# A change to a kernel

A Trainium2 kernel in raw Bass. Each change is traced through the code before it is run; then its result is given, and at the end why.

## The inputs

The reference program's inputs, by name, type and shape:

~~~text
x: float32 [4, 256, 128]
ctx_768: float32 [4, 512, 96]
L0_xattn_Wq: float32 [128, 512]
L0_xattn_Wk: float32 [96, 512]
L0_xattn_Wv: float32 [96, 512]
L0_xattn_Wo: float32 [512, 128]
L0_xattn_bo: float32 [128]
L0_ffn_w1: float32 [128, 512]
L0_ffn_b1: float32 [512]
L0_ffn_w2: float32 [512, 128]
L0_ffn_b2: float32 [128]
L1_xattn_Wq: float32 [128, 128]
L1_xattn_bq: float32 [128]
L1_xattn_Wk: float32 [96, 128]
L1_xattn_bk: float32 [128]
L1_xattn_Wv: float32 [96, 128]
L1_xattn_bv: float32 [128]
L1_xattn_W1: float32 [128, 256]
L1_xattn_b1: float32 [256]
L1_xattn_W2: float32 [256, 128]
L1_xattn_b2: float32 [128]
L1_ffn_Wg: float32 [128, 8]
L1_ffn_W1: float32 [8, 128, 512]
L1_ffn_W2: float32 [8, 512, 128]
L1_ffn_W3: float32 [8, 128, 512]
~~~

## The kernel

This version passes the check below. Parts that the changes do not touch are left out, as marked.

~~~python
from contextlib import ExitStack
import concourse.bass as bass
from concourse import mybir
ALU = mybir.AluOpType
ACT = mybir.ActivationFunctionType
F32 = mybir.dt.float32
F16 = mybir.dt.float16
AX_X = mybir.AxisListType.X
P = 128
B = 4
S = 256
T = 2
C = 512
CD = 96
KT = C // P
H0, DH0 = 8, 64
H1, DH1 = 16, 8
M0 = H0 * DH0 // P
FF = 4
E = 8
MAGIC = 12582912.0
FIX = 256.0
STEP = 64
BREAK = STEP * MAGIC
EPS = 1e-5
SEL0 = 64
SEL1 = 96
VW = DH1 + 1
PLACES = {
    0: {"max": (1.5, 1.0), "sum": 1.38, "av": (-0.38, 0.96), "f_ln": -0.65, "f_xn": 0.92, "f_xT": 1.2,
        "up0": (1.4, 0.13), "round": 1.57, "floor": 2.0, "nodes": 2.17, "slope": 3.0, "interp": 3.5, "ident": 3.7,
        "down0": 4.26, "q1_ln": 4.45, "q1_xn": 4.74, "q1_xT": 5.3, "q1": 6.29, "k1": 2.03, "bounce": 5.87,
        "sT": 4.02, "oT": (5.14, 0.74), "aT": (5.76, 0.9), "y0": (6.08, 1.12), "v0": (3.6, 1.0),
        "k0": (2.01, 0.41), "q0_ln": -0.27, "q0_xn": 1.32, "q0_xT": 1.04, "q0": (1.92, 0.5), "v1": 5.11,
        "zeros": 3.67, "init": (1.0, 2.0), "rows": 0.84},
    1: {"max": (2.4, 1.01), "av": (0.3, 1.0), "f_ln": 0.18, "f_xn": 1.29, "f_xT": 1.39, "up0": (1.87, 0.4),
        "round": 2.76, "floor": 2.8, "nodes": 3.39, "slope": 4.4, "interp": 5.2, "ident": 5.69, "down0": 5.86,
        "q1_ln": 8.4, "q1_xn": 9.17, "q1_xT": 10.0, "q1": 11, "k1": 9.53, "bounce": 11.61, "sT": 4.1,
        "oT": (4.64, 2.0), "aT": (6.0, 2.0), "y0": (7.3, 2.0), "oT1": (4.52, 0.7), "aT1": 6.54, "h1": 8.28,
        "y1": 9.07, "v1": 5.94, "stage": (0.62, 1.9), "split": (0.6, 1.9), "ex_ln": (11.14, 1.0),
        "ex_xn": (12.57, 1.0), "ex_xT": (12.68, 1.0), "logits": (14.14, 1.0), "route": 16.14, "rows": 2.43},
}
SHIFTED = {
    (0, 'init'): (0.81, 2.0), (0, 'k0'): (3.3, 0.6), (0, 'max'): (3.9, 0.65), (0, 'q0'): (6.4, 0.5),
    (0, 'q0_xT'): 5.8, (0, 'q0_xn'): 5.08, (0, 'rows'): 0.26, (0, 'v0'): (7.61, 0.7), (1, 'av'): (-0.19, 1.0),
    (1, 'k0'): (2.01, 0.61), (1, 'max'): (1.87, 1.0), (1, 'q0'): (1.33, 0.5), (2, 'down0'): 4.35,
    (2, 'f_ln'): 0.02, (2, 'interp'): 3.48, (2, 'q1'): 5.66, (2, 'slope'): 2.71, (2, 'sum'): 2.35,
    (2, 'v0'): (3.6, 1.02), (3, 'av'): (-0.45, 0.96), (3, 'nodes'): 2.58, (3, 'oT'): (5.14, 0.71), (3, 'sT'): 3.68,
    (3, 'v1'): 5.23, (4, 'av'): (0.05, 1.0), (4, 'bounce'): 12.04, (4, 'down0'): 7.55, (4, 'f_ln'): 1.46,
    (4, 'f_xT'): 2.5, (4, 'f_xn'): 2.1, (4, 'floor'): 3.9, (4, 'ident'): 6.9, (4, 'interp'): 6.3,
    (4, 'nodes'): 4.19, (4, 'oT'): (5.0, 1.99), (4, 'round'): 3.55, (4, 'rows'): 2.08, (4, 'slope'): 5.5,
    (4, 'up0'): (2.97, 0.4), (5, 'down0'): 6.46, (5, 'f_xT'): 1.72, (5, 'oT1'): (4.69, 0.7),
    (5, 'split'): (-0.81, 1.9), (5, 'stage'): (0.5, 2.08), (5, 'y1'): 8.94, (6, 'aT1'): 6.21, (6, 'h1'): 7.87,
    (6, 'max'): (2.62, 1.01), (6, 'oT1'): (4.19, 0.7), (6, 'y1'): 8.74, (7, 'ex_ln'): (11.42, 1.0)}
def schedule():
    placed = []
    def put(it, place, *step):
        heads = H0 if it < B else H1
        if place >= heads:
            it, place = it + 1, place - heads
        placed.append((it, place, len(placed), step))
    first = [("init", 0), ("warm", 10), ("ln", "q0", 0), ("split_w", 0), ("cT", 0), ("warm", 6), ("xn", "q0", 0), ("k0", 0, 0), ("warm", 4), ("xT", "q0", 0), ("k0", 0, 1), ("k0", 0, 2), ("k0", 0, 3),
             ("q0", 0, 0), ("q0", 0, 1), ("stack0", 0), ("split_w", 1), ("cT", 1), ("ln", "q0", 1), ("v0", 0, 0), ("v0", 0, 1), ("xn", "q0", 1), ("init", 1),
             ("v0", 0, 2), ("v0", 0, 3), ("cT", 2), ("cT", 3), ("xT", "q0", 1),
             ("max", 0, 0, 0), ("k0", 1, 0), ("max", 0, 0, 1), ("k0", 1, 1), ("max", 0, 0, 2), ("k0", 1, 2), ("max", 0, 0, 3), ("rows", 0, 0, 0)]
    for what in first:
        put(-1, 0, *what)
    for n, h in enumerate(range(4, H0)):
        put(0, 0.5 + 0.6 * n, "max", 0, 0, h)
    put(0, 3.1, "rows", 0, 0, 1)
    put(0, 0.1, "k0", 1, 3)
    for i in range(2):
        put(0, 0.7 + 0.6 * i, "q0", 1, i)
    for it in range(2 * B):
        layer, b = it // B, it % B
        heads = H0 if layer == 0 else H1
        at = PLACES[layer]
        def step(name, *what, n=0):
            place = SHIFTED.get((it, name), at[name])
            put(it, place if not isinstance(place, tuple) else place[0] + n * place[1], *what)
        nxt = (layer, b + 1) if b + 1 < B else (1, 0) if layer == 0 else None
        if nxt:
            put(it, 1.7 if it == 0 else -0.01, "stack0" if nxt[0] == 0 else "stack1", nxt[1])
            for h in range(H0 if nxt[0] == 0 else H1):
                n = h if (nxt[0] == layer) else h / 2
                step("max", "max", *nxt, h, n=n)
                if h % 4 == 3:
                    first_max, distance = SHIFTED.get((it, "max"), at["max"])
                    put(it, first_max + n * distance + SHIFTED.get((it, "rows"), at["rows"]), "rows", *nxt, h // 4)
        for h in range(heads):
            put(it, h, "sc", layer, b, h)
            if layer == 0:
                put(it, h + SHIFTED.get((it, "sum"), at["sum"]), "sum", b, h)
        for g in range(heads // 4):
            first_chunk, distance = SHIFTED.get((it, "av"), at["av"])
            for c in range(4):
                put(it, 4 * g + 4 + first_chunk + c * distance, "av", layer, b, g, c)
        if 1 <= it <= B:
            step("sT", "sT", it - 1)
# ... lines 100 to 153 left out
        for chunk, kind in ((11, "ln"), (13, "xn"), (15, "xT")):
# ... lines 155 to 172 left out
def project1(put, b):
    for i in range(T):
        put("oT1", i, "oT1", b, i)
    put("aT1", 0, "aT1", b)
    put("h1", 0, "h1", b)
    put("y1", 0, "y1", b)
def tokens(put, b, n):
    put("ex_ln", n, "ln", "ex", b)
    put("ex_xn", n, "xn", "ex", b)
    put("ex_xT", n, "xT", "ex", b)
    put("logits", n, "logits", b)
def build(nc, t, out):
    ctx = ExitStack()
    with ctx:
        def sb(name, shape, dt=F32):
            return ctx.enter_context(nc.sbuf_tensor(name, shape, dt))
        def sem(name):
            return ctx.enter_context(nc.semaphore(name))
        def sems(name, n):
            return [sem(f"{name}{i}") for i in range(n)]
        ident = sb("ident", [P, P])
        x_sb = sb("x_sb", [P, B * T, P])
        cT = sb("cT", [CD, 2, B * C], F16)
        wc = sb("wc", [CD, 2, 2 * H0 * DH0 + 2 * P], F16)
        wq0 = sb("wq0", [P, H0 * DH0])
# ... lines 198 to 212 left out
        f1b2 = sb("f1b2", [P, P])
        region = sb("region", [P, 24576], F16)
        kA = region[:, 0:8192].rearrange("p (b h k) -> p b h k", b=2, h=H0)
        kB = region[:, 8192:16384].rearrange("p (b h k) -> p b h k", b=2, h=H0)
        qA = region[:, 16384:20480].rearrange("p (b h k) -> p b h k", b=2, h=H0)
        qB = region[:, 20480:24576].rearrange("p (b h k) -> p b h k", b=2, h=H0)
        ew = [region[:, 8192 * i:8192 * (i + 1)].rearrange("p (s e n) -> p s e n", s=2, e=E) for i in range(3)]
        kS = sb("kS", [P, 2, H1, C], F16)
        qS = sb("qS", [P, 2, H1, S], F16)
        kx = sb("kx", [P, 2, M0, C], F16)
        qx = sb("qx", [P, 2, M0, S], F16)
        v0 = sb("v0", [P, 2, KT, H0 * DH0])
        VR = VW * H1 + 32 - VW
        v1 = v0[:, 0, :, :].rearrange("p k n -> p (k n)")[:, 0:2 * KT * VR].rearrange("p (b k n) -> p b k n", b=2, k=KT)
        stage = v0[:, 1, 0:2, :]
        probs = sb("probs", [P, 8, KT * S])
        raw = probs[:, 0:2, :].rearrange("p a b -> p (a b)")[:, 0:B * KT * CD].rearrange("p (c d) -> p c d", d=CD)
        wc_in = probs[0:CD, 2:4, :].rearrange("p a b -> p (a b)")[:, 0:2 * H0 * DH0 + 2 * P]
        xn = sb("xn", [P, 2, T, P])
        xT = sb("xT", [P, 2, S])
        xh = qS[:, 0, 0:8, :].rearrange("p h n -> p (h n)").rearrange("p (s n) -> p s n", s=2)
        cmp_ = kS[:, 0, 0:4, :].rearrange("p h n -> p (h n)").bitcast(F32).rearrange("p (s t e f) -> p s t e f", s=2, t=B * T, e=E)
        mx = sb("mx", [P, 2, T, H1])
        stats = sb("stats", [P, T, 6])
        meanvar = sb("meanvar", [P, 2, T, 2])
        veps = sb("veps", [P, 2, T])
        rstd = sb("rstd", [P, 2, T])
        mhalf = sb("mhalf", [P, T])
        euler = sb("euler", [P, 1])
        ones = sb("ones", [P, 32])
        node_bias = sb("node_bias", [P, 2])
        osb = sb("osb", [P, 4, S])
        ssb = sb("ssb", [P, 2, S])
        rden = sb("rden", [P, T, H1])
        a0 = sb("a0", [P, M0 * P])
        aT = sb("aT", [P, M0 * P])
        ytmp = sb("ytmp", [P, T, P])
        lg = kS[:, 0, 4:6, :].rearrange("p h n -> p (h n)").bitcast(F32).rearrange("p (i t e) -> p i t e", i=8, t=B * T)
        gs = sb("gs", [P, 4, B * T])
        tri = sb("tri", [P, E, E])
        comb = sb("comb", [P, B * T, E])
        fixed = [v.rearrange("p (i n) -> p i n", n=FF * S) for v in (
            kS[:, 1, :, :].rearrange("p h n -> p (h n)").bitcast(F32), region[:, 16384:24576].bitcast(F32))]
        warm_in = qx[:, 0, 0:2, :].rearrange("p m n -> p (m n)")
        psums = sb("psums", [P, 4, S])
        mrow = sb("mrow", [4, S], F16)
        sg = probs[:, 0, :].rearrange("p (a b) -> p a b", a=2)
        hp = probs[:, 1, :].rearrange("p (a b) -> p a b", a=2)
        hh = probs[:, 2:6, :].bitcast(F16).rearrange("p (b s) (f n) -> p b s f n", b=2, f=FF)
        p_sc = ctx.enter_context(nc.psum_tensor("p_sc", [P, 2, 512], F32))
        p_o = ctx.enter_context(nc.psum_tensor("p_o", [P, 2, 512], F32))
        p_misc = ctx.enter_context(nc.psum_tensor("p_misc", [P, 4, 512], F32))
        dk = nc.dram_tensor("k_scratch", (B, P, 2, C), F16).ap()
        dq = nc.dram_tensor("q_scratch", (B, P, 2, S), F16).ap()
        ld_x, ld_c = sems("ld_x", 2), sems("ld_c", 2)
# ... lines 268 to 275 left out
        misc_free = sems("misc_free", 4)
        ln_var, ln_rstd, ln_xn = sem("ln_var"), sem("ln_rstd"), sem("ln_xn")
        k_hi, q_hi = sem("k_hi"), sem("q_hi")
        k_stacked, q_stacked = sem("k_stacked"), sem("q_stacked")
# ... lines 280 to 290 left out
        order = schedule()
        norms = [tuple(at) for kind, *at in order if kind == "ln"]
        misc = {}
        ring = {"short": False, 0: 0, 1: 0, 2: 0, 3: 0}
        def misc_take(pe, key):
            bank = len(misc) % 4 if not ring["short"] else 2 + len(misc) % 2
            ring[bank] += 1
            use = ring[bank]
            if use > 1:
                pe.wait_ge(misc_free[bank], use - 1)
            misc[key] = (bank, use)
            return p_misc[:, bank, :], misc_full[bank]
        def misc_wait(eng, key):
            bank, use = misc[key]
            eng.wait_ge(misc_full[bank], use)
            return p_misc[:, bank, :], misc_free[bank]
        def misc_done(eng, key):
            bank, use = misc[key]
            eng.wait_ge(misc_free[bank], use)
        block = ctx.enter_context(nc.Block())
        def head_number(layer, b, h):
            return b * H0 + h if layer == 0 else B * H0 + b * H1 + h
        def group_number(layer, b, g):
            return b * 2 + g if layer == 0 else B * 2 + b * 4 + g
        @block.tensor
        def _(pe):
            def transposes(key, parts):
                ps, full = misc_take(pe, key)
                at = 0
                for src in parts:
                    k, m = src.shape
                    last = pe.transpose(ps[0:m, at:at + k], src, ident[0:k, 0:k])
                    at += k
                last.then_inc(full, 1)
            def context(b):
                if b < 2:
                    pe.wait_ge(ld_c[b], 16)
                if b == 0:
                    pe.wait_ge(const_pe, 1)
                transposes(("cT", b), [raw[:, b * KT + i, :] for i in range(KT)])
            def warm(n):
                pe.wait_ge(warm_set, 1)
                for _ in range(n):
                    pe.matmul(p_o[:, 1, :], warm_in[:, 0:P], warm_in, start=True, stop=True)
            def keys0(b, m):
                if b == 0 and m == 0:
                    pe.wait_ge(wc_split, 1)
                if m == 0:
                    misc_done(pe, ("cT", b))
                ps, full = misc_take(pe, ("k0", b, m))
                for i, (ws, cs) in enumerate(((0, 0), (1, 0), (0, 1))):
                    last = pe.matmul(ps, wc[:, ws, m * P:(m + 1) * P], cT[:, cs, b * C:(b + 1) * C], start=(i == 0), stop=(i == 2))
                last.then_inc(full, 1)
            def values0(b, kt):
                if b == 0 and kt == 0:
                    pe.wait_ge(wc_split, 2)
                ps, full = misc_take(pe, ("v0", b, kt))
                for i, (cs, ws) in enumerate(((0, 0), (0, 1), (1, 0))):
                    last = pe.matmul(ps, cT[:, cs, b * C + kt * P:b * C + (kt + 1) * P], wc[:, ws, H0 * DH0:2 * H0 * DH0],
                                     start=(i == 0), stop=(i == 2))
                last.then_inc(full, 1)
            def xt(kind, b):
                n = norms.index((kind, b))
                pe.wait_ge(ln_xn, n + 1)
                transposes(("xT", kind, b), [xn[:, n % 2, i, :] for i in range(T)])
            def queries0(b, i):
                n = norms.index(("q0", b))
                if b == 0 and i == 0:
                    pe.wait_ge(ld_w0, 16)
                misc_done(pe, ("xT", "q0", b))
                ps, full = misc_take(pe, ("q0", b, i))
                for m in (2 * i, 2 * i + 1):
                    last = pe.matmul(ps[:, (m % 2) * S:(m % 2 + 1) * S], wq0[:, m * P:(m + 1) * P], xT[:, n % 2, :],
                                     start=True, stop=True)
                last.then_inc(full, 1)
            def maxima(layer, b, h):
                u = head_number(layer, b, h)
                if h == 0:
# ... lines 369 to 375 left out
                for i in range(T):
                    ps, full = misc_take(pe, ("max", layer, b, h, i))
                    pe.matmul(ps, q[:, i * P:(i + 1) * P], k, start=True, stop=True).then_inc(full, 1)
            def rows(layer, b, g):
                last = {misc["max", layer, b, h, i][0]: ("max", layer, b, h, i) for h in range(4 * g, 4 * g + 4) for i in range(T)}
                for key in last.values():
                    misc_done(pe, key)
                transposes(("rows", layer, b, g), [mx[:, b % 2, i, 4 * g:4 * g + 4] for i in range(T)])
# ... lines 384 to 402 left out
            def attend(layer, b, g, c):
# ... lines 404 to 425 left out
                else:
# ... lines 427 to 431 left out
                    if c == 3:
                        last.then_inc(av_done, 1)
            def sums_t(b):
                pe.wait_ge(o_free, 2 * (b + 1))
                transposes(("sT", b), [ssb[:, g, i * P:(i + 1) * P] for i in range(T) for g in range(2)])
            def heads_t(b, i):
                transposes(("oT", b, i), [osb[:, m, i * P:(i + 1) * P] for m in range(M0)])
            def heads_back(b, i):
                misc_done(pe, ("oT", b, i))
                transposes(("aT", b, i), [a0[:, m * P:(m + 1) * P] for m in range(M0)])
            def project0(b, i):
                if b == 0 and i == 0:
                    pe.wait_ge(ld_w1, 16 * 6)
                misc_done(pe, ("aT", b, i))
                ps, full = misc_take(pe, ("y0", b, i))
                for m in range(M0):
                    last = pe.matmul(ps[:, 0:P], aT[:, m * P:(m + 1) * P], wo0[:, m, :], start=(m == 0), stop=(m == M0 - 1))
                last.then_inc(full, 1)
            def up0(b, i):
                n = norms.index(("f", b))
                misc_done(pe, ("xT", "f", b))
                ps, full = misc_take(pe, ("h0", b, i))
                for f in (2 * i, 2 * i + 1):
                    last = pe.matmul(ps[:, (f % 2) * S:(f % 2 + 1) * S], f0w1[:, f * P:(f + 1) * P], xT[:, n % 2, :],
                                     start=True, stop=True)
                last.then_inc(full, 1)
            def down0(b):
                pe.wait_ge(hidden, b + 1)
                ps, full = misc_take(pe, ("z0", b))
                hid = fixed[b // 2][:, 0, :]
                for i in range(T):
                    for f in range(FF):
                        last = pe.matmul(ps[:, i * P:(i + 1) * P], hid[:, f * S + i * P:f * S + (i + 1) * P], f0w2[:, f, :],
                                         start=(f == 0), stop=(f == FF - 1))
                last.then_inc(full, 1)
            def keys1(b):
                if b == 0:
                    pe.wait_ge(ld_w2, 16 * 9)
                ps, full = misc_take(pe, ("k1", b))
                at = 2 * H0 * DH0
                for i, (ws, cs) in enumerate(((0, 0), (1, 0), (0, 1))):
                    last = pe.matmul(ps, wc[:, ws, at:at + P], cT[:, cs, b * C:(b + 1) * C], start=(i == 0), stop=(i == 2))
                last.then_inc(full, 1)
            def values1(b):
                ps, full = misc_take(pe, ("v1", b))
                at = 2 * H0 * DH0 + P
                for kt in range(KT):
                    for i, (cs, ws) in enumerate(((0, 0), (0, 1), (1, 0))):
                        last = pe.matmul(ps[:, kt * P:(kt + 1) * P], cT[:, cs, b * C + kt * P:b * C + (kt + 1) * P], wc[:, ws, at:at + P],
                                         start=(i == 0), stop=(i == 2))
                last.then_inc(full, 1)
            def queries1(b):
                n = norms.index(("q1", b))
                misc_done(pe, ("xT", "q1", b))
                ps, full = misc_take(pe, ("q1", b))
                pe.matmul(ps[:, 0:S], wq1[:, :], xT[:, n % 2, :], start=True, stop=True).then_inc(full, 1)
            def heads_t1(b, i):
                if i == 0:
                    pe.wait_ge(o_free, 2 * B + 4 * (b + 1))
                transposes(("oT1", b, i), [osb[:, g, i * P:(i + 1) * P] for g in range(4)])
            def heads_back1(b):
                misc_done(pe, ("oT1", b, 0))
                misc_done(pe, ("oT1", b, 1))
                transposes(("aT1", b), [a0[:, i * P:(i + 1) * P] for i in range(T)])
            def up1(b):
                misc_done(pe, ("aT1", b))
                ps, full = misc_take(pe, ("h1", b))
                for f in range(2):
                    last = pe.matmul(ps[:, f * S:(f + 1) * S], f1w1[:, f * P:(f + 1) * P], aT[:, 0:S], start=True, stop=True)
                last.then_inc(full, 1)
            def down1(b):
                misc_done(pe, ("h1", b))
                ps, full = misc_take(pe, ("y1", b))
                for i in range(T):
                    for f in range(2):
                        last = pe.matmul(ps[:, i * P:(i + 1) * P], ssb[:, f, i * P:(i + 1) * P], f1w2[:, f, :],
                                         start=(f == 0), stop=(f == 1))
                last.then_inc(full, 1)
            def logits(b):
                n = norms.index(("ex", b))
                misc_done(pe, ("xT", "ex", b))
                ps, full = misc_take(pe, ("logits", b))
                for i in range(T):
                    last = pe.matmul(ps[:, i * E:(i + 1) * E], xT[:, n % 2, i * P:(i + 1) * P], wg[:, :], start=True, stop=True)
                last.then_inc(full, 1)
# ... lines 517 to 554 left out
            def down_last(f):
# ... lines 556 to 564 left out
                if f == FF - 1:
                    last.then_inc(y_full, 1)
            steps = {"dn_last": down_last, "warm": warm, "cT": context, "k0": keys0, "v0": values0, "xT": xt, "q0": queries0, "max": maxima, "rows": rows, "sc": scores,
                     "av": attend, "sT": sums_t, "oT": heads_t, "aT": heads_back, "y0": project0, "up0": up0, "down0": down0,
                     "k1": keys1, "v1": values1, "q1": queries1, "oT1": heads_t1, "aT1": heads_back1, "h1": up1, "y1": down1,
                     "logits": logits, "gu": gate_up, "dn": down}
            for kind, *at in order:
                if kind in steps:
                    steps[kind](*at)
        @block.vector
        def _(dve):
            chain = [0]
            def link(ins):
                chain[0] += 1
                ins.then_inc(dve_chain, 1)
                dve.wait_ge(dve_chain, chain[0])
            def norm(kind, b):
                n = norms.index((kind, b))
                if n < 2:
                    dve.wait_ge(ld_x[n], 16)
                for i in range(T):
                    last = dve.bn_stats(stats[:, i, :], x_sb[:, b * T + i, :])
                link(last)
                for i in range(T):
                    last = dve.bn_aggr(meanvar[:, n % 2, i, :], stats[:, i, :])
                last.then_inc(ln_var, 1)
                dve.wait_ge(ln_var, n + 1)
            def normed(kind, b):
                n = norms.index((kind, b))
                dve.wait_ge(ln_rstd, n + 1)
                if n >= 2:
                    misc_done(dve, ("xT", *norms[n - 2]))
                for i in range(T):
                    last = dve.tensor_scalar(xn[:, n % 2, i, :], x_sb[:, b * T + i, :], meanvar[:, n % 2, i, 0:1],
                                             rstd[:, n % 2, i:i + 1], ALU.subtract, ALU.mult)
                last.then_inc(ln_xn, 1)
            def xt(kind, b):
                if kind == "ex":
                    dve.wait_ge(xh_hi, b + 1)
                    ps, free = misc_wait(dve, ("xT", kind, b))
                    dve.tensor_tensor(xh[:, 1, b * S:(b + 1) * S], ps[:, 0:S], xh[:, 0, b * S:(b + 1) * S], ALU.subtract).then_inc(free, 1)
            def split_w(n):
                cols = slice(0, H0 * DH0) if n == 0 else slice(H0 * DH0, None)
                dve.wait_ge(wc_hi, n + 1)
                dve.tensor_tensor(wc[:, 1, cols], wc_in[:, cols], wc[:, 0, cols], ALU.subtract).then_inc(wc_split, 1)
            def context(b):
                dve.wait_ge(c_hi, b + 1)
                ps, free = misc_wait(dve, ("cT", b))
                cols = slice(b * C, (b + 1) * C)
                dve.tensor_tensor(cT[:, 1, cols], ps[0:CD, :], cT[:, 0, cols], ALU.subtract).then_inc(free, 1)
            def keys0(b, m):
                dve.wait_ge(k_hi, b * M0 + m + 1)
                ps, free = misc_wait(dve, ("k0", b, m))
                dve.tensor_tensor(kx[:, 1, m, :], ps, kx[:, 0, m, :], ALU.subtract).then_inc(free, 1)
            def queries0(b, i):
                dve.wait_ge(q_hi, b * 2 + i + 1)
                ps, free = misc_wait(dve, ("q0", b, i))
                dve.tensor_tensor(qx[:, 1, 2 * i:2 * i + 2, :].rearrange("p m n -> p (m n)"), ps,
                                  qx[:, 0, 2 * i:2 * i + 2, :].rearrange("p m n -> p (m n)"), ALU.subtract).then_inc(free, 1)
            def maxima(layer, b, h):
                for i in range(T):
                    ps, free = misc_wait(dve, ("max", layer, b, h, i))
                    dve.tensor_reduce(mx[:, b % 2, i, h:h + 1], ps, AX_X, ALU.max).then_inc(free, 1)
            def init(n):
                if n < 2:
                    dve.memset(kB[SEL0:P, n, :, :].rearrange("p h k -> p (h k)").bitcast(F32), 0.0).then_inc(zero_kb, 1)
                    dve.memset(qB[SEL0:P, n, :, :].rearrange("p h k -> p (h k)").bitcast(F32), 0.0).then_inc(zero_kb, 1)
                    dve.wait_ge(zero_kb, 2 * n + 2)
            def rows(layer, b, g):
                heads = slice(4 * g, 4 * g + 4)
                dst = qB[SEL0:SEL0 + 4, b % 2, heads, :] if layer == 0 else qS[SEL1:SEL1 + 4, b % 2, heads, :]
                misc_done(dve, ("rows", layer, b, g))
                dve.tensor_copy(dst, mrow[:, :].unsqueeze(1).broadcast_to([4, 4, S])).then_inc(rows_set, 1)
                dve.wait_ge(rows_set, group_number(layer, b, g) + 1)
            def sums_t(b):
                ps, free = misc_wait(dve, ("sT", b))
                dve.reciprocal(rden[:, :, 0:H0], ps.rearrange("p (i h r) -> p i h r", i=T, r=32)[:, :, :, 0]).then_inc(free, 1)
                misc_done(dve, ("sT", b))
            def heads_t(b, i):
                ps, free = misc_wait(dve, ("oT", b, i))
                dve.tensor_tensor(a0[:, :].rearrange("p (h d) -> p h d", h=H0), ps.rearrange("p (h d) -> p h d", h=H0),
                                  rden[:, i, 0:H0].unsqueeze(2).broadcast_to([P, H0, DH0]), ALU.mult).then_inc(free, 1)
            def add_to_x(b, key, bias, tiles=slice(0, T)):
                ps, free = misc_wait(dve, key)
                n = tiles.stop - tiles.start
                tokens, biased = x_sb[:, b * T:(b + 1) * T, :][:, tiles, :], ytmp[:, tiles, :]
                dve.tensor_tensor(biased, ps[:, 0:n * P].rearrange("p (a b) -> p a b", a=n),
                                  bias.unsqueeze(1).broadcast_to([P, n, P]), ALU.add).then_inc(free, 1)
                misc_done(dve, key)
                link(dve.tensor_tensor(tokens, tokens, biased, ALU.add))
            def project0(b, i):
                if b == 0 and i == 0:
                    dve.wait_ge(ld_w1, 16 * 6)
                    dve.tensor_scalar(f0b1x[:, :], f0b1[:, :], FIX, None, ALU.mult).then_inc(f0b1_set, 1)
                add_to_x(b, ("y0", b, i), bo0[:, :], slice(i, i + 1))
            def rounded(b):
                N, F, G, Y1 = (fixed[b // 2][:, i, :] for i in range(4))
                for i in range(2):
                    misc_done(dve, ("h0", b, i))
                link(dve.tensor_scalar(N, N, MAGIC, MAGIC, ALU.add, ALU.subtract))
                link(dve.tensor_scalar(Y1, N, -4 * FIX, 4 * FIX - 1, ALU.max, ALU.min))
            def floor(b):
                N, F, G, Y1 = (fixed[b // 2][:, i, :] for i in range(4))
                link(dve.tensor_scalar(G, Y1, -(STEP - 1) / 2, BREAK, ALU.add, ALU.add))
                dve.scalar_tensor_tensor(F, G, BREAK, Y1, ALU.subtract, ALU.subtract).then_inc(breaks, 1)
                dve.wait_ge(breaks, b + 1)
            def slope(b):
                N, F, G, Y1 = (fixed[b // 2][:, i, :] for i in range(4))
                dve.wait_ge(nodes, 2 * (b + 1))
                link(dve.tensor_tensor(Y1, Y1, G, ALU.subtract))
                link(dve.scalar_tensor_tensor(F, F, -FIX / STEP, Y1, ALU.mult, ALU.mult))
            def interp(b):
                N, F, G, Y1 = (fixed[b // 2][:, i, :] for i in range(4))
                link(dve.scalar_tensor_tensor(G, G, FIX, F, ALU.mult, ALU.add))
            def identity(b):
                N, F, G, Y1 = (fixed[b // 2][:, i, :] for i in range(4))
                link(dve.tensor_scalar(G, G, MAGIC, MAGIC + 4 * FIX - 1, ALU.add, ALU.subtract))
                dve.scalar_tensor_tensor(N, N, 4 * FIX - 1, G, ALU.max, ALU.add).then_inc(hidden, 1)
                dve.wait_ge(hidden, b + 1)
            def add0(b):
                ps, free = misc_wait(dve, ("z0", b))
                flat = ytmp[:, :, :].rearrange("p a b -> p (a b)")
                dve.scalar_tensor_tensor(ytmp[:, :, :], ps[:, 0:T * P].rearrange("p (a b) -> p a b", a=T), 1.0 / FIX,
                                         f0b2[:, :].unsqueeze(1).broadcast_to([P, T, P]), ALU.mult, ALU.add).then_inc(free, 1)
                misc_done(dve, ("z0", b))
                link(dve.tensor_scalar(flat, flat, FIX, MAGIC, ALU.mult, ALU.add))
                link(dve.tensor_scalar(flat, flat, MAGIC, 1.0 / FIX, ALU.subtract, ALU.mult))
                link(dve.tensor_tensor(x_sb[:, b * T:(b + 1) * T, :], x_sb[:, b * T:(b + 1) * T, :], ytmp[:, :, :], ALU.add))
            def keys1(b):
                dve.wait_ge(k_hi, B * M0 + b + 1)
                ps, free = misc_wait(dve, ("k1", b))
                dve.scalar_tensor_tensor(kx[:, 1, 0, :], ps, bk1[:, 0:1], kx[:, 0, 0, :], ALU.add, ALU.subtract).then_inc(free, 1)
            def values1(b):
                ps, free = misc_wait(dve, ("v1", b))
                if b == 0:
                    dve.wait_ge(stack_init, 6)
                for kt in range(KT):
                    last = dve.tensor_tensor(v1[:, b % 2, kt, 0:VW * H1].rearrange("p (h c) -> p h c", c=VW)[:, :, 0:DH1],
                                             ps[:, kt * P:(kt + 1) * P].rearrange("p (h d) -> p h d", h=H1),
                                             bv1[:, :].rearrange("p (h d) -> p h d", h=H1), ALU.add)
                last.then_inc(free, 1)
            def queries1(b):
                dve.wait_ge(q_hi, 2 * B + b + 1)
                ps, free = misc_wait(dve, ("q1", b))
                dve.scalar_tensor_tensor(qx[:, 1, 0, :], ps[:, 0:S], bq1[:, 0:1], qx[:, 0, 0, :], ALU.add, ALU.subtract).then_inc(free, 1)
            def heads_t1(b, i):
                ps, free = misc_wait(dve, ("oT1", b, i))
                cols = ps.rearrange("p (h r) -> p h r", r=32)
                link(dve.reciprocal(rden[:, i, :], cols[:, :, DH1]))
                dve.tensor_tensor(a0[:, i * P:(i + 1) * P].rearrange("p (h d) -> p h d", h=H1), cols[:, :, 0:DH1],
                                  rden[:, i, :].unsqueeze(2).broadcast_to([P, H1, DH1]), ALU.mult).then_inc(free, 1)
            def add1(b):
                add_to_x(b, ("y1", b), f1b2[:, :])
            def logits(b):
                ps, free = misc_wait(dve, ("logits", b))
                dve.tensor_copy(lg[:, 0, b * T:(b + 1) * T, :], ps[:, 0:T * E].rearrange("p (t e) -> p t e", t=T)).then_inc(free, 1)
                misc_done(dve, ("logits", b))
            def route(half):
                NT = B * T // 2
                r = slice(half * NT, half * NT + NT)
                logit, dif = (lg[:, i, r, :] for i in range(2))
                top = gs[:, 0, r]
                def wide(v):
                    return v.unsqueeze(2).broadcast_to([P, NT, E])
                link(dve.tensor_reduce(top, logit, AX_X, ALU.max))
                dve.tensor_tensor(dif, logit, wide(top), ALU.subtract).then_inc(gate_dif, 1)
            def shares(half):
                NT = B * T // 2
                r = slice(half * NT, half * NT + NT)
                ex, prob = (lg[:, i, r, :] for i in (2, 3))
                norm_, inv = (gs[:, i, r] for i in (1, 2))
                dve.wait_ge(gate_exp, half + 1)
                link(dve.tensor_reduce(norm_, ex, AX_X, ALU.add))
                link(dve.reciprocal(inv, norm_))
                link(dve.tensor_tensor(prob, ex, inv.unsqueeze(2).broadcast_to([P, NT, E]), ALU.mult))
            def compare(half):
                NT = B * T // 2
                prob = lg[:, 3, half * NT:(half + 1) * NT, :]
                for i in range(NT):
                    this = prob[:, i, :].unsqueeze(2).broadcast_to([P, E, E])
                    other = prob[:, i, :].unsqueeze(1).broadcast_to([P, E, E])
                    dve.tensor_tensor(cmp_[:, 0, half * NT + i, :, :], other, this, ALU.is_gt)
                    last = dve.tensor_tensor(cmp_[:, 1, half * NT + i, :, :], other, this, ALU.is_equal)
                link(last)
            def rank(half):
                NT = B * T // 2
                r = slice(half * NT, half * NT + NT)
                picked = lg[:, 4, r, :]
                great, same = (cmp_[:, i, r, :, :].rearrange("p t e f -> p t (e f)") for i in range(2))
                link(dve.tensor_tensor(same, same, tri[:, :, :].rearrange("p e f -> p (e f)").unsqueeze(1).broadcast_to([P, NT, E * E]), ALU.mult))
                link(dve.tensor_tensor(great, great, same, ALU.add))
                link(dve.tensor_reduce(picked, cmp_[:, 0, r, :, :], AX_X, ALU.add))
            def best(half):
                NT = B * T // 2
                r = slice(half * NT, half * NT + NT)
                prob, picked = (lg[:, i, r, :] for i in (3, 4))
                top, norm_, inv = (gs[:, i, r] for i in range(3))
                link(dve.scalar_tensor_tensor(picked, picked, 1.5, prob, ALU.is_lt, ALU.mult))
                link(dve.tensor_reduce(top, picked, AX_X, ALU.add))
                link(dve.tensor_scalar(norm_, top, 1e-8, None, ALU.add))
                link(dve.reciprocal(inv, norm_))
                link(dve.tensor_tensor(comb[:, r, :], picked, inv.unsqueeze(2).broadcast_to([P, NT, E]), ALU.mult))
            def product(k):
                dve.wait_ge(sg_done, k + 1)
                if k >= 2:
                    dve.wait_ge(hl_done, k - 1)
                dve.tensor_tensor(hp[:, k % 2, :], sg[:, k % 2, :], p_sc[:, k % 2, :], ALU.mult).then_inc(hp_done, 1)
            def low(k):
                n, f = k // FF, k % FF
                dve.wait_ge(hh_done, k + 1)
                dve.tensor_tensor(hh[:, n % 2, 1, f, :], hp[:, k % 2, :], hh[:, n % 2, 0, f, :], ALU.subtract).then_inc(hl_done, 1)
            def mix(n):
                half, e = n // E, n % E
                dve.wait_ge(y_full, n + 1)
                if n:
                    dve.wait_ge(y_free, n)
                for i in range(4):
                    tt = half * 4 + i
                    last = dve.scalar_tensor_tensor(x_sb[:, tt, :], p_o[:, n % 2, i * P:(i + 1) * P], comb[:, tt, e:e + 1],
                                                    x_sb[:, tt, :], ALU.mult, ALU.add)
                last.then_inc(y_free, 1)
            def activate(n, f):
                k = n * FF + f
                if n < 2 * E:
                    product(k)
                if k:
                    low(k - 1)
                if f == 3 and n:
                    mix(n - 1)
            dve.memset(warm_in.bitcast(F32), 0.0).then_inc(warm_set, 1)
            steps = {"split_w": split_w, "cT": context, "ln": norm, "xn": normed, "xT": xt, "k0": keys0, "q0": queries0, "init": init, "max": maxima, "rows": rows, "sT": sums_t, "oT": heads_t,
                     "y0": project0, "round": rounded, "floor": floor, "slope": slope, "interp": interp, "ident": identity, "down0": add0,
                     "k1": keys1, "v1": values1, "q1": queries1, "oT1": heads_t1, "y1": add1, "logits": logits, "route": route, "shares": shares, "compare": compare, "rank": rank,
                     "best": best, "act": activate, "mix": mix}
            for kind, *at in order:
                if kind in steps:
                    steps[kind](*at)
        @block.scalar
        def _(act):
            def copy_out(dst, key, src=lambda ps: ps):
                ps, free = misc_wait(act, key)
                act.copy(dst, src(ps)).then_inc(free, 1)
            def split_w(n):
                cols = slice(0, H0 * DH0) if n == 0 else slice(H0 * DH0, None)
                act.wait_ge(*((ld_wk0, 16) if n == 0 else (ld_wc, 48)))
                act.copy(wc[:, 0, cols], wc_in[:, cols]).then_inc(wc_hi, 1)
            def context(b):
                ps, _free = misc_wait(act, ("cT", b))
                act.copy(cT[:, 0, b * C:(b + 1) * C], ps[0:CD, :]).then_inc(c_hi, 1)
            def keys0(b, m):
                if b and m == 0:
                    act.wait_ge(k_stacked, 96 * b)
                ps, _free = misc_wait(act, ("k0", b, m))
                act.copy(kx[:, 0, m, :], ps).then_inc(k_hi, 1)
            def values0(b, kt):
                copy_out(v0[:, b % 2, kt, :], ("v0", b, kt))
            def xt(kind, b):
                n = norms.index((kind, b))
                if kind != "ex":
                    copy_out(xT[:, n % 2, :], ("xT", kind, b), lambda ps: ps[:, 0:S])
                else:
                    ps, _free = misc_wait(act, ("xT", kind, b))
                    act.copy(xT[:, n % 2, :], ps[:, 0:S])
                    act.copy(xh[:, 0, b * S:(b + 1) * S], ps[:, 0:S]).then_inc(xh_hi, 1)
            def queries0(b, i):
                if b and i == 0:
                    act.wait_ge(q_stacked, 96 * b)
                ps, _free = misc_wait(act, ("q0", b, i))
                act.copy(qx[:, 0, 2 * i:2 * i + 2, :].rearrange("p m n -> p (m n)"), ps).then_inc(q_hi, 1)
            def rows(layer, b, g):
                n = group_number(layer, b, g)
                if n:
                    act.wait_ge(rows_set, n)
                copy_out(mrow[:, :], ("rows", layer, b, g), lambda ps: ps[0:4, 0:S])
            def softmax(layer, b, h):
                u = head_number(layer, b, h)
                n = group_number(layer, b, h // 4)
                if u == 2:
                    act.wait_ge(wc_split, 2)
                for half in range(2):
                    act.wait_ge(sc_full[half], u + 1)
                    if half == 0 and n > 1:
                        act.wait_ge(av_done, n - 1)
                    act.activation(probs[:, h % 8, half * 512:(half + 1) * 512], p_sc[:, half, :], ACT.Exp,
                                   scale=(DH0 if layer == 0 else DH1) ** -0.5).then_inc(sc_free[half], 1)
            def outputs(layer, b, g, c):
                if c < 3:
                    return
# ... lines 853 to 859 left out
            def heads_back(b, i):
                copy_out(aT[:, :], ("aT", b, i))
            def up0(b, i):
                if b == 0 and i == 0:
                    act.wait_ge(f0b1_set, 1)
                ps, free = misc_wait(act, ("h0", b, i))
                for f in (2 * i, 2 * i + 1):
                    last = act.activation(fixed[b // 2][:, 0, f * S:(f + 1) * S], ps[:, (f % 2) * S:(f % 2 + 1) * S], ACT.Identity,
                                          bias=f0b1x[:, f:f + 1], scale=FIX)
                last.then_inc(free, 1)
            def nodes_at(b):
                G, Y1 = (fixed[b // 2][:, i, :] for i in (2, 3))
                act.wait_ge(breaks, b + 1)
                act.activation(Y1, G, ACT.Gelu, bias=node_bias[:, 1:2], scale=1 / FIX).then_inc(nodes, 1)
                act.wait_ge(nodes, 2 * b + 1)
                act.activation(G, G, ACT.Gelu, bias=node_bias[:, 0:1], scale=1 / FIX).then_inc(nodes, 1)
            def keys1(b):
                if b == 0:
                    act.wait_ge(k_stacked, 96 * B)
                else:
                    act.wait_ge(k_bounced, 16 * b)
                ps, _free = misc_wait(act, ("k1", b))
                act.activation(kx[:, 0, 0, :], ps, ACT.Identity, bias=bk1[:, 0:1]).then_inc(k_hi, 1)
            def queries1(b):
                if b == 0:
                    act.wait_ge(q_stacked, 96 * B)
                else:
                    act.wait_ge(q_bounced, 16 * b)
                ps, _free = misc_wait(act, ("q1", b))
                act.activation(qx[:, 0, 0, :], ps[:, 0:S], ACT.Identity, bias=bq1[:, 0:1]).then_inc(q_hi, 1)
            def heads_back1(b):
                copy_out(aT[:, 0:S], ("aT1", b), lambda ps: ps[:, 0:S])
            def up1(b):
                ps, free = misc_wait(act, ("h1", b))
                act.activation(ssb[:, 0, :], ps[:, 0:S], ACT.Relu, bias=f1b1[:, 0:1])
                act.activation(ssb[:, 1, :], ps[:, S:2 * S], ACT.Relu, bias=f1b1[:, 1:2]).then_inc(free, 1)
            def activate(n, f):
                k = n * FF + f
                if n < 2 * E:
                    if k == 0:
                        act.wait_ge(av_done, 6 * B)
                    act.wait_ge(gu_full, k + 1)
                    act.activation(sg[:, k % 2, :], p_misc[:, k % 2, :], ACT.Silu).then_inc(sg_done, 1)
                if k:
                    last_n, last_f = (k - 1) // FF, (k - 1) % FF
                    act.wait_ge(hp_done, k)
                    if last_n >= 2 and last_f == 0:
                        act.wait_ge(y_full, last_n - 1)
                    act.copy(hh[:, last_n % 2, 0, last_f, :], hp[:, (k - 1) % 2, :]).then_inc(hh_done, 1)
            steps = {"split_w": split_w, "cT": context, "k0": keys0, "v0": values0, "xT": xt, "q0": queries0, "rows": rows, "sc": softmax, "av": outputs,
                     "aT": heads_back, "up0": up0, "nodes": nodes_at, "k1": keys1, "q1": queries1, "aT1": heads_back1, "h1": up1,
                     "act": activate}
            for kind, *at in order:
                if kind in steps:
                    steps[kind](*at)
        @block.gpsimd
        def _(pool):
            chain = [0]
            def link(ins):
                chain[0] += 1
                ins.then_inc(pool_chain, 1)
                pool.wait_ge(pool_chain, chain[0])
            def norm(kind, b):
                n = norms.index((kind, b))
                pool.wait_ge(ln_var, n + 1)
                link(pool.tensor_scalar(veps[:, n % 2, :], meanvar[:, n % 2, :, 1], EPS, None, ALU.add))
                pool.tensor_tensor(rstd[:, n % 2, :], veps[:, n % 2, :], mhalf[:, :], ALU.pow).then_inc(ln_rstd, 1)
                pool.wait_ge(ln_rstd, n + 1)
            def select(heads):
                link(pool.affine_select(out=heads, in_=heads, compare_op=ALU.not_equal, fill=-1.0, base=0,
                                        pattern=[[-1, 4], [0, C]], channel_multiplier=1))
            def init(n):
                if n < 2:
                    pool.wait_ge(zero_kb, 2 * n + 1)
                    for g in range(H0 // 4):
                        select(kB[SEL0:P, n, 4 * g:4 * g + 4, :])
                elif n < 4:
                    link(pool.memset(qS[:, n - 2, :, :].rearrange("p h k -> p (h k)").bitcast(F32), 0.0))
                elif n == 4:
                    link(pool.memset(tri[:, :, :], 1.0))
                    link(pool.affine_select(out=tri[:, :, :], in_=tri[:, :, :], compare_op=ALU.is_gt, fill=0.0, base=0,
                                            pattern=[[1, E], [-1, E]], channel_multiplier=0))
                    link(pool.memset(kS[:, 0, :, :].rearrange("p h k -> p (h k)").bitcast(F32), 0.0))
                    for g in range(H1 // 4):
                        select(kS[SEL1:P, 0, 4 * g:4 * g + 4, :])
                else:
                    pool.wait_ge(av_done, 2 * (B - 1))
                    link(pool.memset(v1, 0.0))
                    for b in range(2):
                        link(pool.memset(v1[:, b, :, 0:VW * H1].rearrange("p k (h c) -> p k h c", c=VW)[:, :, :, DH1], 1.0))
                pool.sem_inc(stack_init, 1)
            def sums(b, h):
                u = head_number(0, b, h)
                n = group_number(0, b, h // 4)
# ... lines 954 to 962 left out
            def route(half):
                r = slice(half * B * T // 2, (half + 1) * B * T // 2)
                pool.wait_ge(gate_dif, half + 1)
                pool.tensor_tensor(lg[:, 2, r, :], euler[:, :].unsqueeze(2).broadcast_to([P, B * T // 2, E]), lg[:, 1, r, :],
                                   ALU.pow).then_inc(gate_exp, 1)
                pool.wait_ge(gate_exp, half + 1)
            def split(c):
                w, e = (c % 2, c // 2) if c < 2 * E else (2, c - 2 * E)
                pool.wait_ge(ld_stage[c % 2], 16 * (c // 2 + 1))
                link(pool.tensor_copy(ew[w][:, 0, e, :], stage[:, c % 2, :]))
                pool.tensor_tensor(ew[w][:, 1, e, :], stage[:, c % 2, :], ew[w][:, 0, e, :], ALU.subtract).then_inc(stage_free, 1)
                pool.wait_ge(stage_free, c + 1)
            link(pool.memset(ident[:, :], 0.0))
            link(pool.affine_select(out=ident[:, :], in_=ident[:, :], compare_op=ALU.not_equal, fill=1.0, base=0,
                                    pattern=[[-1, P]], channel_multiplier=1))
            pool.sem_inc(const_pe, 1)
            link(pool.memset(mhalf[:, :], -0.5))
            link(pool.memset(node_bias[:, 0:1], -BREAK / FIX))
            link(pool.memset(node_bias[:, 1:2], (STEP - BREAK) / FIX))
            link(pool.memset(ones[:, :], 1.0))
            link(pool.memset(euler[:, :], 2.718281828459045))
            pool.sem_inc(const_pe, 1)
            steps = {"ln": norm, "sum": sums, "init": init, "route": route, "split": split}
            for kind, *at in order:
                if kind in steps:
                    steps[kind](*at)
        @block.sync
        def _(sp):
            def row(v):
                return v.rearrange("(a d) -> a d", a=1).partition_broadcast(P)
# ... lines 993 to 995 left out
            sp.dma_start(wc_in[:, 0:H0 * DH0], t["L0_xattn_Wk"]).then_inc(ld_wk0, 16)
            sp.dma_start(x_sb[:, 0:T, :], x_in[:, 0, :, :]).then_inc(ld_x[0], 16)
            sp.dma_start(wq0[:, :], t["L0_xattn_Wq"]).then_inc(ld_w0, 16)
            sp.dma_start(wc_in[:, H0 * DH0:2 * H0 * DH0], t["L0_xattn_Wv"]).then_inc(ld_wc, 16)
# ... lines 1000 to 1002 left out
            sp.dma_start(raw[:, KT:, :], t["ctx_768"][1:B].rearrange("b (k p) d -> p (b k) d", p=P)).then_inc(ld_c[1], 16)
            sp.dma_start(x_sb[:, T:, :], t["x"][1:B].rearrange("b (i p) d -> p (b i) d", p=P)).then_inc(ld_x[1], 16)
            def stack0(b):
                for src, what, landed, a, bb in ((kx, "k0", k_stacked, kA, kB), (qx, "q0", q_stacked, qA, qB)):
# ... lines 1007 to 1010 left out
                    for i in range(2):
                        rows = slice(64 * i, 64 * i + 64)
                        low = 0 if what == "k0" else 1
                        sp.dma_start(a[0:64, b % 2, i::2, :], src[rows, 0, :, :]).then_inc(landed, 16)
                        sp.dma_start(a[64:128, b % 2, i::2, :], src[rows, low, :, :]).then_inc(landed, 16)
                        sp.dma_start(bb[0:64, b % 2, i::2, :], src[rows, 1 - low, :, :]).then_inc(landed, 16)
            def bounce(b):
                for src, key, bounced, scr in ((kx, "k1", k_bounced, dk), (qx, "q1", q_bounced, dq)):
                    misc_done(sp, (key, b))
                    sp.dma_start(scr[b], src[:, :, 0, :]).then_inc(bounced, 16)
# ... lines 1021 to 1031 left out
            def zeros():
                misc_done(sp, ("z0", 1))
                sp.wait_ge(stack_init, 5)
                sp.dma_start(kS[3 * DH1:P, 1, :, :], kS[3 * DH1:P, 0, :, :]).then_inc(stack_copied, 16)
# ... lines 1036 to 1067 left out
            for half in range(2):
                sp.wait_ge(y_free, E * (half + 1))
                sp.dma_start(out.rearrange("b (i p) d -> p (b i) d", p=P)[:, half * 4:half * 4 + 4, :],
                             x_sb[:, half * 4:half * 4 + 4, :]).then_inc(stored, 16)
            sp.wait_ge(stored, 32)
_INS = ['x', 'ctx_768', 'L0_xattn_Wq', 'L0_xattn_Wk', 'L0_xattn_Wv', 'L0_xattn_Wo', 'L0_xattn_bo', 'L0_ffn_w1', 'L0_ffn_b1',
        'L0_ffn_w2', 'L0_ffn_b2', 'L1_xattn_Wq', 'L1_xattn_bq', 'L1_xattn_Wk', 'L1_xattn_bk', 'L1_xattn_Wv', 'L1_xattn_bv',
        'L1_xattn_W1', 'L1_xattn_b1', 'L1_xattn_W2', 'L1_xattn_b2', 'L1_ffn_Wg', 'L1_ffn_W1', 'L1_ffn_W2', 'L1_ffn_W3']
def kernel(**inputs):
# ... lines 1077 to 1082 left out
    for name in _INS:
# ... lines 1084 to 1088 left out
        aps[name] = nc.dram_tensor(f"in_{name}_dram", a.shape, _mybir.dt.from_np(a.dtype), kind="ExternalInput").ap()
    out = nc.dram_tensor("out_dram", (B, S, P), _mybir.dt.float32, kind="ExternalOutput").ap()
# ... lines 1091 to 1094 left out
~~~

## The check

Each version is built for the chip and then run in the instruction-level simulator with its race detector on. The run must end, and the outputs must be finite and agree with the reference within bounds. A version can fail by a data race, a semaphore race, a deadlock, NaN or inf, wrong values, a read of memory that it has not written, or a refusal by the build. The simulator fills memory that was never written with NaN and refuses most reads of bytes that still belong to an earlier tile.

## Change 1, to the kernel above

~~~diff
--- before.py
+++ after.py
@@ -31,7 +31,7 @@
         "up0": (1.4, 0.13), "round": 1.57, "floor": 2.0, "nodes": 2.17, "slope": 3.0, "interp": 3.5, "ident": 3.7,
         "down0": 4.26, "q1_ln": 4.45, "q1_xn": 4.74, "q1_xT": 5.3, "q1": 6.29, "k1": 2.03, "bounce": 5.87,
         "sT": 4.02, "oT": (5.14, 0.74), "aT": (5.76, 0.9), "y0": (6.08, 1.12), "v0": (3.6, 1.0),
-        "k0": (2.01, 0.41), "q0_ln": -0.27, "q0_xn": 1.32, "q0_xT": 1.04, "q0": (1.92, 0.5), "v1": 5.11,
+        "k0": (2.01, 0.41), "q0_ln": -0.27, "q0_xn": 0.95, "q0_xT": 1.04, "q0": (1.92, 0.5), "v1": 5.11,
         "zeros": 3.67, "init": (1.0, 2.0), "rows": 0.84},
     1: {"max": (2.4, 1.01), "av": (0.3, 1.0), "f_ln": 0.18, "f_xn": 1.29, "f_xT": 1.39, "up0": (1.87, 0.4),
         "round": 2.76, "floor": 2.8, "nodes": 3.39, "slope": 4.4, "interp": 5.2, "ident": 5.69, "down0": 5.86,
@@ -237,6 +237,7 @@
         meanvar = sb("meanvar", [P, 2, T, 2])
         veps = sb("veps", [P, 2, T])
         rstd = sb("rstd", [P, 2, T])
+        shift = sb("shift", [P, 2, T])
         mhalf = sb("mhalf", [P, T])
         euler = sb("euler", [P, 1])
         ones = sb("ones", [P, 32])
@@ -589,15 +590,6 @@
                     last = dve.bn_aggr(meanvar[:, n % 2, i, :], stats[:, i, :])
                 last.then_inc(ln_var, 1)
                 dve.wait_ge(ln_var, n + 1)
-            def normed(kind, b):
-                n = norms.index((kind, b))
-                dve.wait_ge(ln_rstd, n + 1)
-                if n >= 2:
-                    misc_done(dve, ("xT", *norms[n - 2]))
-                for i in range(T):
-                    last = dve.tensor_scalar(xn[:, n % 2, i, :], x_sb[:, b * T + i, :], meanvar[:, n % 2, i, 0:1],
-                                             rstd[:, n % 2, i:i + 1], ALU.subtract, ALU.mult)
-                last.then_inc(ln_xn, 1)
             def xt(kind, b):
                 if kind == "ex":
                     dve.wait_ge(xh_hi, b + 1)
@@ -792,7 +784,7 @@
                 if f == 3 and n:
                     mix(n - 1)
             dve.memset(warm_in.bitcast(F32), 0.0).then_inc(warm_set, 1)
-            steps = {"split_w": split_w, "cT": context, "ln": norm, "xn": normed, "xT": xt, "k0": keys0, "q0": queries0, "init": init, "max": maxima, "rows": rows, "sT": sums_t, "oT": heads_t,
+            steps = {"split_w": split_w, "cT": context, "ln": norm, "xT": xt, "k0": keys0, "q0": queries0, "init": init, "max": maxima, "rows": rows, "sT": sums_t, "oT": heads_t,
                      "y0": project0, "round": rounded, "floor": floor, "slope": slope, "interp": interp, "ident": identity, "down0": add0,
                      "k1": keys1, "v1": values1, "q1": queries1, "oT1": heads_t1, "y1": add1, "logits": logits, "route": route, "shares": shares, "compare": compare, "rank": rank,
                      "best": best, "act": activate, "mix": mix}
@@ -808,6 +800,15 @@
                 cols = slice(0, H0 * DH0) if n == 0 else slice(H0 * DH0, None)
                 act.wait_ge(*((ld_wk0, 16) if n == 0 else (ld_wc, 48)))
                 act.copy(wc[:, 0, cols], wc_in[:, cols]).then_inc(wc_hi, 1)
+            def normed(kind, b):
+                n = norms.index((kind, b))
+                act.wait_ge(ln_rstd, n + 1)
+                if n >= 2:
+                    misc_done(act, ("xT", *norms[n - 2]))
+                for i in range(T):
+                    last = act.activation(xn[:, n % 2, i, :], x_sb[:, b * T + i, :], ACT.Identity, bias=shift[:, n % 2, i:i + 1],
+                                          scale=rstd[:, n % 2, i:i + 1])
+                last.then_inc(ln_xn, 1)
             def context(b):
                 ps, _free = misc_wait(act, ("cT", b))
                 act.copy(cT[:, 0, b * C:(b + 1) * C], ps[0:CD, :]).then_inc(c_hi, 1)
@@ -906,7 +907,7 @@
                     if last_n >= 2 and last_f == 0:
                         act.wait_ge(y_full, last_n - 1)
                     act.copy(hh[:, last_n % 2, 0, last_f, :], hp[:, (k - 1) % 2, :]).then_inc(hh_done, 1)
-            steps = {"split_w": split_w, "cT": context, "k0": keys0, "v0": values0, "xT": xt, "q0": queries0, "rows": rows, "sc": softmax, "av": outputs,
+            steps = {"split_w": split_w, "cT": context, "xn": normed, "k0": keys0, "v0": values0, "xT": xt, "q0": queries0, "rows": rows, "sc": softmax, "av": outputs,
                      "aT": heads_back, "up0": up0, "nodes": nodes_at, "k1": keys1, "q1": queries1, "aT1": heads_back1, "h1": up1,
                      "act": activate}
             for kind, *at in order:
@@ -922,8 +923,10 @@
             def norm(kind, b):
                 n = norms.index((kind, b))
                 pool.wait_ge(ln_var, n + 1)
+                pool.tensor_scalar(shift[:, n % 2, :], meanvar[:, n % 2, :, 0], -1.0, None, ALU.mult)
                 link(pool.tensor_scalar(veps[:, n % 2, :], meanvar[:, n % 2, :, 1], EPS, None, ALU.add))
-                pool.tensor_tensor(rstd[:, n % 2, :], veps[:, n % 2, :], mhalf[:, :], ALU.pow).then_inc(ln_rstd, 1)
+                link(pool.tensor_tensor(rstd[:, n % 2, :], veps[:, n % 2, :], mhalf[:, :], ALU.pow))
+                pool.tensor_tensor(shift[:, n % 2, :], shift[:, n % 2, :], rstd[:, n % 2, :], ALU.mult).then_inc(ln_rstd, 1)
                 pool.wait_ge(ln_rstd, n + 1)
             def select(heads):
                 link(pool.affine_select(out=heads, in_=heads, compare_op=ALU.not_equal, fill=-1.0, base=0,
~~~

### Trace

1. The diff, hunk by hunk:
 - `PLACES[0]["q0_xn"]`: 1.32 becomes 0.95; `q0_xT` stays 1.04.
 - New SBUF buffer `shift` [P, 2, T] F32, 16 bytes per partition.
 - DVE loses `normed` and its entry in `steps`, and with it the waits on `ln_rstd` and on `misc_free` through `misc_done`.
 - ACT gains `normed`: two activations that read `x_sb`, `shift`, `rstd`, write `xn`, and increment `ln_xn`.
 - ACT `steps` gains `"xn": normed`.
 - Pool `norm` writes `shift = -mean`, then `veps`, then a linked `rstd`, then `shift *= rstd` carrying `ln_rstd`.

2. Placement. ACT also runs `xt`, which waits for the transposes, and those wait `ln_xn, n + 1`. Could ACT meet `xT` before `xn`? At the old 1.32 > 1.04 it would block on itself. At 0.95 it does not. The iteration-0 overrides are `q0_xn` 5.08 and `q0_xT` 5.8. Other pairs: f 0.92/1.2, q1 4.74/5.3; layer 1 f 1.29/1.39 (iteration 4: 2.1/2.5, iteration 5: 1.29/1.72), q1 9.17/10.0, ex 12.57/12.68; the late chunks are 13/15. In `first`, each `xn` stands before its `xT`. No pair is reversed.

3. ACT's other wait is `misc_done(act, ("xT", *norms[n - 2]))`. For kinds other than ex, ACT itself frees that bank, so xT(n-2) must precede xn(n) on ACT. The calls that use these places are partly left out, so the norm order is read from `first`, the places, and the data dependencies: q0(0), q0(1), q0(2), q0(3), f(0), q1(0), f(1), q1(1), f(2), q1(2), f(3), q1(3), then ex. First: n=2 has xn at iteration 0, 5.08; xT q0(0) is in `first`. Middle: n=5, q1(0), follows xT q0(3) from an iteration earlier. Last: ex(3) needs xT ex(1). For ex, DVE frees the bank after `xh_hi`, which ACT gave in the earlier xT step. The wait always points back. `misc` keys exist because the PE block is emitted first.

4. Does ACT starve for `ln_rstd`? Its producer is the ln step: DVE's `bn_aggr` gives `ln_var`, then Pool. At the start, DVE `init(0)` gives `zero_kb` 2, Pool's `init(0)` needs 1, then both do ln q0(0); `ln_rstd` becomes 1, and ACT's wait is n+1 = 1. For n=15 the value is 16, matched by one increment per norm. Each printed wait looks to an earlier step.

5. The first Pool write of `shift` has no link. Can `shift *= rstd` read it stale? Two linked instructions stand between. The Trainium skill's GPSIMD page says program order is no barrier between cores, yet core k starts N+1 only after its share of N, and an instruction completes when all eight cores have finished with writes landed. The wait on `veps` therefore comes after every core left the first instruction. Each operand also keeps its partitions, so no core reads another core's output. A start order alone does not prove the first write landed, but write completion means the tensor block's writes have drained, and the `rstd` link adds a second such wait. This closes on the two `link` waits.

6. `rstd` no longer carries `ln_rstd`. `link(pool.tensor_tensor(rstd...))` completes before the last multiply issues, and that multiply increments `ln_rstd`. ACT's wait therefore covers both scalars.

7. The write-after-read on `rstd` and `shift`. Pool norm(n) writes slot n % 2, read by ACT at n-2. Formerly the reader was DVE, ahead of `ln_var` on its queue; that order is gone. What replaces it? ACT xn(n-2) → PE xT → ACT copy → PE projection → a DVE step that waits for the projection → DVE ln(n) → `ln_var` → Pool.
 - n=2: DVE `queries0(0, ·)` in `first` waits `q_hi`, before ln at -0.27 of iteration 0.
 - n=3: `queries0(1, ·)` sits at 0.7 and 1.3 of iteration 0, before ln at iteration 1.
 - n=4: q0(2) at 6.4 of iteration 0, before ln f(0) at 0.02 of iteration 2.
 - n=5: q0(3) at 1.33 of iteration 1, before 4.45 of iteration 2.
 - n=6: f(0) is consumed by `rounded`, which waits for both `h0` banks, at 1.57 of iteration 2, before ln f(1).
 - n=7: q1(0) at 5.66 of iteration 2, before iteration 3's 4.45.
 - n=12 and 13: f(3) and q1(3) are consumed in iteration 5, before the ex norms.
 - n=14 and 15: the DVE ex `xt` and logits steps of ex(0) and ex(1) come earlier.

 Each reuse is closed by a semaphore chain.

8. `meanvar` has the same question: DVE no longer waits `ln_rstd` before `bn_aggr` rewrites a slot that Pool reads. The chain of step 7 passes through Pool's `ln_rstd` (both Pool reads precede it), so Pool's reads at n-2 are finished.

9. `xn` itself: ACT writes slot n % 2 after the freeing of the xT(n-2) bank, which follows PE's completed transposes. PE reads n after `ln_xn`, now incremented by ACT alone on the second activation. Does the increment cover tile 0? The Trainium skill calls ScalarE's queue strict FIFO, and both activations are the same shape on one pipe; the second's completion covers the first.

10. `x_sb`. ACT reads tile b after DVE's write: `add_to_x` and `add0` link before ln, then `ln_var`, then `ln_rstd`. The loads are covered by DVE's `ld_x` waits at n<2. The next writers come later: `y0(b)` after attention on q0(b), `add0` after `hidden`, `y1` after q1's attention, `mix` after logits have built the gates. All depend on the xn that read the tile.

11. Lost knowledge. PE formerly learned at `ln_xn` that DVE had reached xn; now only that it reached ln. Printed PE reads of DVE results have their own waits: `misc_done` on cT, oT, oT1 and, in `rows`, the max keys, `hidden`, `wc_split`, `warm_set`. Those in `scores` and `attend` are left out.

12. Legality and value. ACTIVATE takes [P, 1] pointers for scale and bias, both SBUF F32; `Identity` already runs with a pointer bias here, and the Trainium skill lists identity as filler in every table set. Pool's operands are SBUF only. The value is x·rstd − mean·rstd = (x − mean)·rstd, equal up to fp32 rounding. A flip in the 1/256 rounding or a gate tie is possible but would need an input on the edge. Growth is 16 bytes; the total cannot be formed.

13. Weighing: the riskiest access is Pool's rewrite of `rstd` and `shift` against ACT's read two norms back. It is closed by DVE's `dve.wait_ge(q_hi, ...)` and `misc_done` on `h0`, and for n=14 and 15 by DVE's ex `xt` and logits steps, ahead of the next `ln_var`. The self-block on ACT is closed by 0.95 < 1.04. The remaining doubt is in left-out lines and rounding. The forecast is a pass.

Verdict before the run: it passes the check (chance of passing: 86 in 100).

### Result

The version passed the check. It also gave the right result on a Trainium2 chip.

## Why change 1 passed

A near version deadlocked:

~~~text
DeadlockException: Deadlock detected!
simulate(): machine quiescent with 9 timeline(s) still parked — deadlock:
  Core 0: ACT waits for PE, PE waits for ACT.
  Core 0: ACT is stuck at I-5407 (TensorCopy, kernel.py:798): misc_full0 (Sem120) is 17 and must be >= 18. PE I-449 (Matmult, kernel.py:323) would add 1, but comes 2 instructions after I-447, where PE is stuck; 68 more instructions would add to it.
  Core 0: PE is stuck at I-447 (EventSemaphore, just before kernel.py:323): ln_xn (Sem130) is 3 and must be >= 4. ACT I-5411 (Activation, kernel.py:809) would add 1, but comes 3 instructions after I-5407, where ACT is stuck; 12 more instructions would add to it.
[cut]
~~~

From that version to this one:

~~~diff
--- before.py
+++ after.py
@@ -32,5 +32,5 @@
         "down0": 4.26, "q1_ln": 4.45, "q1_xn": 4.74, "q1_xT": 5.3, "q1": 6.29, "k1": 2.03, "bounce": 5.87,
         "sT": 4.02, "oT": (5.14, 0.74), "aT": (5.76, 0.9), "y0": (6.08, 1.12), "v0": (3.6, 1.0),
-        "k0": (2.01, 0.41), "q0_ln": -0.27, "q0_xn": 1.32, "q0_xT": 1.04, "q0": (1.92, 0.5), "v1": 5.11,
+        "k0": (2.01, 0.41), "q0_ln": -0.27, "q0_xn": 0.95, "q0_xT": 1.04, "q0": (1.92, 0.5), "v1": 5.11,
         "zeros": 3.67, "init": (1.0, 2.0), "rows": 0.84},
     1: {"max": (2.4, 1.01), "av": (0.3, 1.0), "f_ln": 0.18, "f_xn": 1.29, "f_xT": 1.39, "up0": (1.87, 0.4),
~~~

ACT now runs both halves of a round trip. `normed` writes `xn` and increments `ln_xn`. PE waits in its `xt` for `ln_xn, n + 1` and transposes. Then ACT's own `xt` waits for that bank's `misc_full` and copies it out.

Each engine follows `order`, so on ACT every `xn` must be placed before its `xT`. This rule comes from the code, and the message confirms it. The line that keeps it is `"q0_xn": 0.95` beside `"q0_xT": 1.04`.

The near version had 1.32 there, the only difference. ACT stopped at I-5407, a copy waiting for `misc_full0` to reach 18. PE's I-449 would add that, but PE was stuck at I-447 with `ln_xn` at 3, needing 4. The missing increment was ACT's I-5411, an Activation queued behind I-5407.

A wait for 4 means n = 3, likely `q0` of batch 3, placed in iteration 1. Iteration 0 has its own values, 5.08 and 5.8, and `first` lists `xn` ahead of `xT`, which fits a stop at the fourth norm.

When DVE ran `normed`, 1.32 was harmless: DVE's `xt` does nothing unless `kind == "ex"`, so no DVE wait for that transpose stood ahead of `xn`.

The trace in hindsight. The forecast was right. Step 2 decided it: it compared 0.95 with 1.04, said that 1.32 would block ACT, and checked the other pairs. The near run confirms that block. Step 13 ranked a slot-reuse hazard above this one, yet named the placement as closed too.

The norm order in steps 3 and 7 rests partly on left-out schedule lines; a wait for 4 at the stop agrees with n = 3 but does not prove the whole order. Step 7 does not spell out n = 8 to 11. The pass settles step 12's rounding doubt for the tested inputs, and the chip gave the right result as well.

To carry over. When a step moves to an engine that also consumes its result through another engine, check for every iteration, overrides included, that the moved producer is placed before that consumer in the engine's own order.
